# A change to a kernel

A Trainium2 kernel in raw Bass. Each change is traced through the code before it is run; then its result is given, and at the end why.

## The inputs

From the reference program:

~~~python
kernel_name = 'mk_flamingo_gated_d4_seqx_r4_e1ae16'
~~~

The reference program's inputs, by name, type and shape:

~~~text
x: float32 [8, 256, 256]
ctx_1024: float32 [8, 77, 256]
mask_BxS2_bf1: bool [8, 77]
g_xattn: float32 [4]
g_ffn: float32 [4]
L0_xattn_fm_w: float32 [16, 16]
L0_xattn_fm_b: float32 [16]
L0_xattn_fc_w: float32 [256, 512]
L0_xattn_fc_b: float32 [256]
L0_ffn_weight: float32 [256, 256]
L1_xattn_Wq: float32 [256, 256]
L1_xattn_bq: float32 [256]
L1_xattn_Wk: float32 [256, 256]
L1_xattn_bk: float32 [256]
L1_xattn_Wv: float32 [256, 256]
L1_xattn_bv: float32 [256]
L1_ffn_W1: float32 [1024, 256]
L1_ffn_b1: float32 [1024]
L1_ffn_W2: float32 [256, 1024]
L1_ffn_b2: float32 [256]
L2_xattn_wq_w: float32 [256, 256]
L2_xattn_wq_b: float32 [256]
L2_xattn_wk_w: float32 [256, 256]
L2_xattn_wk_b: float32 [256]
L2_xattn_wv_w: float32 [256, 256]
L2_xattn_wv_b: float32 [256]
L2_xattn_wo_w: float32 [256, 256]
L2_xattn_wo_b: float32 [256]
L2_ffn_router_w: float32 [8, 256]
L2_ffn_w1: float32 [8, 256, 1024]
L2_ffn_w2: float32 [8, 1024, 256]
L3_xattn_W1: float32 [256, 256]
L3_xattn_b1: float32 [256]
L3_xattn_W2: float32 [256, 256]
L3_xattn_b2: float32 [256]
L3_xattn_gamma: float32 [256]
L3_xattn_beta: float32 [256]
L3_ffn_weights: float32 [256, 256]
L3_ffn_scale: float32 [256]
L3_ffn_bias: float32 [256]
~~~

## The kernel

This version passes the check below. Parts that the changes do not touch are left out, as marked.

~~~python
B, S, D = 8, 256, 256
P = 128
CH = D // P
TT = B * S // P
TB = S // P
KEYS = 77
NK = B * KEYS
HALF = NK // 2
HEADS = 16
HG = 4
GR = HEADS // HG
GK = HG * KEYS
FF = 4 * D
E = 8
# ... lines 15 to 17 left out
PAIRS = B // 2
ITEMS = 2 * GR
BIG = 1e38
MAGIC = 12582912.0
QB = 127.0
EPS_Q = 1e-5
def build(nc, a, out, phases=8):
# ... lines 25 to 31 left out
    AX = mybir.AxisListType
    ctx = ExitStack()
    with ctx:
        def sb(name, shape, dt=f32):
            return ctx.enter_context(nc.sbuf_tensor(name, shape, dt))
        def sem(name):
            return ctx.enter_context(nc.semaphore(name))
        seeds = []
        def counted(name):
            s = sem(name)
            seeds.append(s)
            return Share(s, 0)
# ... lines 44 to 46 left out
            def past(self, n):
                return n + (self.base + 1)
        def shared(name, per_phase):
            s, base, out = counted(name).sem, 0, {}
            for n, k in per_phase.items():
                out[n] = Share(s, base)
                base += k
            return out
        class Chain:
            def __init__(self, eng, s, base=0):
                self.eng, self.s, self.base, self.n = eng, s, base, 0
            def step(self, ins):
                self.n += 1
                ins.then_inc(self.s.sem, 1)
            def settle(self):
                self.eng.wait_ge(self.s.sem, self.s.past(self.base + self.n))
            def link(self, ins):
                self.step(ins)
                self.settle()
        def apart(eng):
            eng.sem_inc(s_apart, 1)
        x = sb("x", [P, TT, D])
        xkeep = sb("xkeep", [P, TT, D])
        experts = sb("experts", [P, 2 * E * CH * FF])
        EW = CH * FF
# ... lines 72 to 88 left out
        tern1 = arena(EW // 2).bitcast(bf16).rearrange("p (c n) -> p c n", c=CH)
        tern2 = arena(EW // 2).bitcast(bf16).rearrange("p (c n) -> p c n", c=FF // P)
        kall = arena(GR * NK).rearrange("p (g n) -> p g n", g=GR)
        vall = arena(B * HEADS * 33, KEYS)
        kb = [arena(GR * GK).rearrange("p (g n) -> p g n", g=GR) for _ in range(2)]
        pr = [arena(TB * GK).rearrange("p (t n) -> p t n", t=TB) for _ in range(2)]
        dd = [arena(TB * GK).rearrange("p (t n) -> p t n", t=TB) for _ in range(2)]
        fmw = arena(2 * P).rearrange("p (g n) -> p g n", g=2)
        b1bc = arena(FF)
        b2bc = arena(D)
# ... lines 99 to 104 stand in the diff
        stage1 = xkeep[:, 0:8, :].rearrange("p t d -> p (t d)")
        stage2 = xkeep[:, 8:16, :].rearrange("p t d -> p (t d)")
        ident = sb("ident", [P, P])
        identb = sb("identb", [P, P], bf16)
        ones = sb("ones", [P, P])
        ctxT = sb("ctxT", [P, CH, NK])
        ctxn = sb("ctxn", [KEYS, B, D])
        xn = [sb(f"xn{i}", [P, TB, D]) for i in range(2)]
        xnT = [sb(f"xnT{i}", [P, CH, S]) for i in range(2)]
        wk = [sb(f"wk{i}", [P, 4, S]) for i in range(2)]
        pt = [sb(f"pt{i}", [KEYS, HG * S]) for i in range(2)]
        oT = [xkeep[:, 8 + 4 * i:12 + 4 * i, :] for i in range(2)]
        row0 = sb("row0", [P, P])
        rows = sb("rows", [1, 3, D])
        cols = sb("cols", [P, 16])
        gates = sb("gates", [P, 2 * 4])
        graw = sb("graw", [P, 2 * 4])
        st = [sb(f"st{i}", [P, TB, 6]) for i in range(2)]
# ... lines 123 to 128 stand in the diff
        rden = [sb(f"rden{i}", [P, 8]) for i in range(2)]
        mx = [sb(f"mx{i}", [P, 8]) for i in range(2)]
        hsel = sb("hsel", [P, 4 + 8])
        mrow8 = sb("mrow8", [P, NK], u8)
        mrow = arena(NK)
        mcol = sb("mcol", [P, B])
        wstat = sb("wstat", [P, 8])
        w3a, w3b, w3f = (xkeep[:, 2 * k:2 * k + 2, :] for k in range(3))
# ... lines 137 to 155 left out
        ps = [ctx.enter_context(nc.psum_tensor(f"ps{i}", [P, 2, 512], f32)) for i in range(4)]
        def bank(i):
            return ps[i // 2][:, i % 2, :]
        xs_d = nc.dram_tensor("expert_in", [MT * P, D], f32).ap()
        ys_d = nc.dram_tensor("expert_out", [MT * P, D], f32).ap()
        L = (0, 1, 2, 3, 4, 5, 6, 7, 8)
        SC = B * GR
        NORMS = (0, 1, 2, 3, 4, 5, 7, 8)
        s_x = sem("s_x")
        s_ctx = sem("s_ctx")
# ... lines 166 to 172 stand in the diff
        s_set = counted("s_set")
        s_setp = counted("s_setp")
        s_ctp = counted("s_ctp")
        s_cta = counted("s_cta")
        s_gate = counted("s_gate")
        stat = shared("stat", {n: TT for n in NORMS})
        rstd = shared("rstd", {n: B for n in NORMS})
        nrm = shared("nrm", {n: B for n in NORMS})
        xtp = shared("xtp", {n: B for n in NORMS})
        xts = shared("xts", {n: B for n in NORMS})
        done = shared("done", {n: 0 if n == 5 else TT for n in L})
        pool = shared("pool", {n: B for n in NORMS})
        dve = shared("dve", {n: TT for n in NORMS})
        act = shared("act", {0: SC, 2: B, 4: SC, 7: B})
        prep_p = {n: counted(f"prep_p{n}") for n in (0, 2, 3, 4)}
        prep_a = {n: counted(f"prep_a{n}") for n in (0, 2, 4)}
# ... lines 189 to 195 stand in the diff
        sc_d = counted("sc_d")
        tk_s = counted("tk_s")
        ex_s = shared("ex_s", {0: SC, 2: B, 4: SC, 7: B})
        pt_p = shared("pt_p", {0: SC, 2: B, 4: SC, 7: B})
        pt_s = shared("pt_s", {0: SC, 2: B, 4: SC, 7: B})
        pv_p = shared("pv_p", {0: SC, 2: B, 4: SC, 7: B})
        o_s = shared("o_s", {0: SC, 4: SC})
        ot_p = shared("ot_p", {0: SC, 4: SC // 2})
        ot_s = shared("ot_s", {0: SC, 4: SC // 2})
        f_p = shared("f_p", {n: TT for n in (0, 1, 3, 4, 8)})
        g_s = counted("g_s")
        hq_s = counted("hq_s")
        ht_p = counted("ht_p")
        ht_s = counted("ht_s")
        h_p = counted("h_p")
        h_b = counted("h_b")
        h_r = counted("h_r")
# ... lines 213 to 218 stand in the diff
        rt_v = counted("rt_v")
        rt_a = counted("rt_a")
        rt_p = counted("rt_p")
        routed = counted("routed")
        s_zero = sem("s_zero")
# ... lines 224 to 226 left out
        s_ga = [sem(f"s_ga{u}") for u in range(PAIRS)]
# ... lines 228 to 246 left out
        rt_m = counted("rt_m")
        rt_i = counted("rt_i")
        rt_c = counted("rt_c")
        cmb = counted("cmb")
        dvx = {n: counted(f"dvx{n}") for n in (2, 3, 7, 8)}
# ... lines 252 to 257 stand in the diff
        def _(sp):
            for s in seeds:
                sp.sem_inc(s, 1)
            sp.sem_inc(s_seeded, 1)
            xv = a["x"].rearrange("b (t p) d -> p (b t) d", p=P)
# ... lines 263 to 276 left out
            sp.dma_start(b1bc, a["bb1"].partition_broadcast(P)).then_inc(s_w[3], 16)
            sp.dma_start(b2bc, a["bb2"].partition_broadcast(P)).then_inc(s_w[3], 16)
# ... lines 279 to 283 left out
            if phases >= 3:
                sp.wait_ge(done[0].sem, done[0].past(TT))
                sp.dma_start(stage2.rearrange("p (c n) -> p c n", c=FF // P),
                             a["bw2"].rearrange("(c p) n -> p c n", p=P)).then_inc(s_w[3], 16)
            sp.wait_ge(s_setp.sem, s_setp.past(3))
            if phases >= 5:
                sp.dma_start(xs_d.rearrange("(j p) d -> p j d", p=P),
                             zeros.unsqueeze(1).broadcast_to([P, MT, D])).then_inc(s_zero, 16)
            if phases >= 6:
# ... lines 293 to 313 left out
                def load(j, u, k):
                    sp.dma_start(xsb[u], xs_d[bass.ds(j * P, P), :]).then_inc(s_ld[u], 16)
                def store(j, u):
                    sp.wait_ge(m_ys.sem, m_ys.past(j + 1))
                    sp.dma_start(ys_d[bass.ds(j * P, P), :], ysb[u]).then_inc(s_st[u].sem, 16)
# ... lines 319 to 329 left out
            if last == 8:
                for b in range(B):
                    sp.wait_ge(done[8].sem, done[8].past(TB * (b + 1)))
                    sp.dma_start(out[b].rearrange("(t p) d -> p t d", p=P), x[:, TB * b:TB * b + TB, :]).then_inc(s_out, 16)
                sp.wait_ge(s_out, 16 * B)
            else:
                sp.wait_ge(done[last].sem, done[last].past(TT))
# ... lines 337 to 339 left out
        def _(gp):
            gp.wait_ge(s_seeded, 1)
            def ln_rstd(n, bb, eps, per=2, src=None, at=0):
                for p in range(2):
                    gp.wait_ge(stat[n].sem, stat[n].past(4 * bb + 2 * p + 2))
                    gp.wait_ge(nrm[n].sem, nrm[n].past(2 * bb))
                    apart(gp)
                    nc.gpsimd.tensor_scalar(rs[p][:, :], mv[p][:, :, 1], eps, None, ALU.add).then_inc(pool[n].sem, 1)
                    gp.wait_ge(pool[n].sem, pool[n].past(2 * bb + p + 1))
                    nc.gpsimd.tensor_tensor(rs[p][:, :], rs[p][:, :], mhalf[:, :], ALU.pow).then_inc(rstd[n].sem, 1)
# ... lines 350 to 355 stand in the diff
                    if not (isinstance(bb, int) and bb == 0):
                        gp.wait_ge(sc_p[n].sem, sc_p[n].past(ITEMS * bb - 1 + p))
                    dst = kb[p].rearrange("p g (h k) -> p g h k", h=HG)
                    if n == 0:
                        src = kall[:, :, bass.ds(b * KEYS, KEYS)].unsqueeze(2).broadcast_to([P, GR, HG, KEYS])
                        sel = hsel[:, 0:4].unsqueeze(1).unsqueeze(3).broadcast_to([P, GR, HG, KEYS])
                        nc.gpsimd.tensor_tensor(dst, src, sel, ALU.mult).then_inc(kb_s[n].sem, 1)
# ... lines 363 to 369 left out
            def biased(n, bb):
                gp.wait_ge(nrm[n].sem, nrm[n].past(2 * bb + 2))
                rows4 = x[:, bass.ds(4 * bb, 4), :]
                nc.gpsimd.tensor_tensor(rows4, rows4, gb[:, n // 4:n // 4 + 1, :].broadcast_to([P, 4, D]), ALU.add
                                        ).then_inc(xb_s[n].sem, 1)
            def heads(n, bb, ahead):
                if n == 0:
                    biased(n, bb)
                if n == 4:
                    for i in range(ITEMS):
                        u = i % 2
                        gp.wait_ge(tk_s.sem, tk_s.past(ITEMS * bb + i + 1))
# ... lines 382 to 393 left out
            gp.wait_ge(prep_a[0].sem, prep_a[0].past(8))
            gp.wait_ge(s_cst, 8 * 16)
            gp.wait_ge(s_setp.sem, s_setp.past(2))
            ln_rstd(0, 0, 1e-5)
            heads_keys(0, 0)
            gp.wait_ge(s_set.sem, s_set.past(5))
            with gp.Fori(0, PAIRS - 1) as bb:
                heads(0, bb, True)
            heads(0, PAIRS - 1, False)
            if phases >= 1:
                with pairs(gp) as bb:
                    ln_rstd(1, bb, 1e-5)
            if phases >= 2:
# ... lines 407 to 414 stand in the diff
                heads_keys(4, 0)
                with gp.Fori(0, PAIRS - 1) as bb:
                    heads(4, bb, True)
                heads(4, PAIRS - 1, False)
            if phases >= 5:
                with pairs(gp) as bb:
                    ln_rstd(5, bb, 1e-5)
                gp.wait_ge(routed.sem, routed.past(1))
                gp.wait_ge(keep_s.sem, keep_s.past(B))
                gp.wait_ge(s_zero, 16)
                for t in range(TT):
                    for k in range(2):
                        gp.indirect_dma_start(xs_d, bass.IndirectOffsetOnAxis(ap=slot[:, k, t:t + 1], axis=0),
                                              xkeep[:, t, :], None).then_inc(s_sc, 16)
            if phases >= 6:
                gp.wait_ge(m_y.sem, m_y.past(MT))
                for u in range(3):
                    gp.wait_ge(s_st[u].sem, s_st[u].past(MT // 3 * 16))
# ... lines 433 to 437 left out
            if phases >= 7:
                with pairs(gp) as bb:
                    ln_rstd(7, bb, 1e-5)
                    for k in range(2):
                        for p in range(2):
                            gp.wait_ge(v2_s.sem, v2_s.past(4 * bb + 2 * k + p + 1))
# ... lines 444 to 446 left out
                            gp.wait_ge(r2_a.sem, r2_a.past(4 * bb + 2 * k + p + 1))
                            nc.gpsimd.tensor_tensor(rs[p][:, :], rs[p][:, :], mhalf[:, :], ALU.pow).then_inc(r2_s.sem, 1)
# ... lines 449 to 452 left out
        def _(ac):
            ac.wait_ge(s_seeded, 1)
            def copy(dst, src):
                return nc.scalar.activation(dst, src, ACT.Copy)
# ... lines 457 to 468 left out
            for j in range(2 * GR):
                ac.wait_ge(prep_p[0].sem, prep_p[0].past(j + 1))
                nc.scalar.activation(kall[:, j // 2, (j % 2) * HALF:(j % 2 + 1) * HALF], bank(j)[:, 0:HALF], ACT.Exp,
                                     bias=cols[:, 0:1]).then_inc(prep_a[0].sem, 1)
            def queries(n, bb):
                for p in range(2):
# ... lines 475 to 478 left out
                    else:
                        for m in range(CH):
                            nc.scalar.activation(wk[p][:, m, :], bank(2 + p)[:, m * S:(m + 1) * S], ACT.Identity,
                                                 bias=cols[:, 12 + m:13 + m], scale=-0.25).then_inc(q_s[n].sem, 1)
            def heads(n, bb, ahead):
# ... lines 484 to 486 left out
                for s in range(ITEMS + 3 + lag):
# ... lines 488 to 495 left out
                    if 0 <= i < ITEMS:
                        u = i % 2
                        row = pr[u]
                        if top:
# ... lines 500 to 504 left out
                            nc.scalar.activation(row[:, :, :], row[:, :, :], ACT.Exp,
                                                 scale=mcol[:, bass.ds(2 * bb + u, 1)]).then_inc(ex_s[n].sem, 1)
# ... lines 507 to 510 left out
                    if 0 <= i < ITEMS:
                        ac.wait_ge(pt_p[n].sem, pt_p[n].past(ITEMS * bb + i + 1))
                        ac.wait_ge(pv_p[n].sem, pv_p[n].past(ITEMS * bb + max(i - 1, 0)))
                        nc.scalar.activation(pt[i % 2][:, :].rearrange("p (u n) -> p u n", u=2), ps[2][0:KEYS, :, :],
                                             ACT.Copy).then_inc(pt_s[n].sem, 1)
                    i = s - 3 - lag
                    if 0 <= i < ITEMS and (not top or i // 2 % 2):
                        k = ITEMS * bb + i if not top else ITEMS // 2 * bb + i // 4 * 2 + i % 2
                        ac.wait_ge(ot_p[n].sem, ot_p[n].past(k + 1))
                        if i < 4:
                            ac.wait_ge(f_p[n].sem, f_p[n].past(4 * bb))
                        copy(oT[i % 2][:, i // 4 if top else i // 2, :], bank(7)[:, 0:S]).then_inc(ot_s[n].sem, 1)
# ... lines 523 to 527 left out
            def single(n, bb, vscale):
                for p in range(2):
                    ac.wait_ge(sc_r[n].sem, sc_r[n].past(2 * bb + p + 1))
                    nc.scalar.activation(pr[p][:, :, 0:KEYS], pr[p][:, :, 0:KEYS], ACT.Exp,
                                         scale=1.0 / 16).then_inc(ex_s[n].sem, 1)
                for p in range(2):
                    ac.wait_ge(pt_p[n].sem, pt_p[n].past(2 * bb + p + 1))
                    ac.wait_ge(pv_p[n].sem, pv_p[n].past(2 * bb))
                    copy(pt[p][:, 0:S], bank(6 + p)[0:KEYS, 0:S]).then_inc(pt_s[n].sem, 1)
            if phases >= 1:
                ac.wait_ge(done[0].sem, done[0].past(TT))
                with pairs(ac) as bb:
                    turned(1, bb, f_p[1], 4)
            if phases >= 2:
                ac.wait_ge(done[1].sem, done[1].past(TT))
                for j in range(4):
                    ac.wait_ge(prep_p[2].sem, prep_p[2].past(j + 1))
                    nc.scalar.activation(kall[:, j // 2, (j % 2) * HALF:(j % 2 + 1) * HALF], bank(j)[:, 0:HALF],
                                         ACT.Identity, bias=cols[:, 3 + j // 2:4 + j // 2]).then_inc(prep_a[2].sem, 1)
                with pairs(ac) as bb:
                    turned(2, bb, q_p[2], 2)
                    for p in range(2):
                        ac.wait_ge(q_p[2].sem, q_p[2].past(2 * bb + p + 1))
                        ac.wait_ge(sc_p[2].sem, sc_p[2].past(2 * bb))
                        for m in range(CH):
                            nc.scalar.activation(wk[p][:, m, :], bank(2 + p)[:, m * S:(m + 1) * S], ACT.Identity,
                                                 bias=cols[:, 1 + m:2 + m]).then_inc(q_s[2].sem, 1)
# ... lines 555 to 582 stand in the diff
                ac.wait_ge(s_set.sem, s_set.past(3))
                for j in range(4):
                    ac.wait_ge(prep_p[4].sem, prep_p[4].past(j + 1))
                    nc.scalar.activation(kall[:, j // 2, (j % 2) * HALF:(j % 2 + 1) * HALF], bank(j)[:, 0:HALF],
                                         ACT.Identity, bias=cols[:, 7 + j // 2:8 + j // 2]).then_inc(prep_a[4].sem, 1)
                ac.wait_ge(prep_v[4].sem, prep_v[4].past(7))
# ... lines 589 to 593 left out
            if phases >= 5:
                ac.wait_ge(done[4].sem, done[4].past(TT))
                with pairs(ac) as bb:
                    for p in range(2):
                        ac.wait_ge(nrm[5].sem, nrm[5].past(2 * bb + p + 1))
                        copy(xkeep[:, bass.ds(4 * bb + 2 * p, 2), :], xn[p][:, :, :]).then_inc(keep_s.sem, 1)
# ... lines 600 to 602 left out
            if phases >= 6:
                ac.wait_ge(routed.sem, routed.past(1))
                def gelu(j):
                    ac.wait_ge(m_h.sem, m_h.past(j + 1))
                    ac.wait_ge(m_tp.sem, m_tp.past(j))
                    nc.scalar.activation(hid[:, :, :].rearrange("p (v c) s -> p v (c s)", v=2), ps[0][:, :, :],
                                         ACT.Gelu).then_inc(m_g.sem, 1)
                def result(j, u, k):
                    ac.wait_ge(m_y.sem, m_y.past(j + 1))
                    ac.wait_ge(s_st[u].sem, s_st[u].past(16 * k))
                    copy(ysb[u], bank(4)[:, 0:D]).then_inc(m_ys.sem, 1)
# ... lines 614 to 623 left out
            if phases >= 7:
                ac.wait_ge(done[6].sem, done[6].past(TT))
                with pairs(ac) as bb:
# ... lines 627 to 631 left out
                    for p in range(2):
                        ac.wait_ge(h7_p.sem, h7_p.past(2 * bb + p + 1))
                        ac.wait_ge(f7_p.sem, f7_p.past(2 * bb))
                        for m in range(CH):
                            ins = nc.scalar.activation(wk[p][:, m, :], bank(2 + p)[:, m * S:(m + 1) * S], ACT.Relu,
                                                       bias=cols[:, 9 + m:10 + m])
# ... lines 638 to 643 left out
        def _(ve):
# ... lines 645 to 663 left out
            def ln(n, bb, used):
                ln_stats(n, bb)
                ln_rows(n, bb, used)
            def residual(n, bb, p, t, src, factor):
                row = x[:, 4 * bb + 2 * p + t, :]
# ... lines 669 to 778 left out
            def single_soft(n, bb, p):
# ... lines 780 to 784 left out
                nc.vector.tensor_tensor(pr[p][:, :, 0:KEYS], sv, mx[p][:, 0:TB].unsqueeze(2)
                                        .broadcast_to([P, TB, KEYS]), ALU.subtract).then_inc(sc_r[n].sem, 1)
            def single_sum(n, bb, p):
                ve.wait_ge(ex_s[n].sem, ex_s[n].past(2 * bb + p + 1))
                nc.vector.tensor_reduce(rden[p][:, 0:TB], pr[p][:, :, 0:KEYS], AX.X, ALU.add).then_inc(s_rd[n].sem, 1)
                ve.wait_ge(s_rd[n].sem, s_rd[n].past(2 * (2 * bb + p) + 1))
                nc.vector.reciprocal(rden[p][:, TB:2 * TB], rden[p][:, 0:TB]).then_inc(s_rd[n].sem, 1)
                ve.wait_ge(s_rd[n].sem, s_rd[n].past(2 * (2 * bb + p) + 2))
            if phases >= 2:
                ve.wait_ge(done[1].sem, done[1].past(TT))
                for j in range(4):
                    ve.wait_ge(prep_p[2].sem, prep_p[2].past(4 + j + 1))
                    nc.vector.tensor_copy(vall[:, j * 512:(j + 1) * 512], bank(4 + j)[0:KEYS, :]).then_inc(prep_v[2].sem, 1)
                with pairs(ve) as bb:
# ... lines 799 to 801 left out
                    for p in range(2):
                        single_sum(2, bb, p)
                        nc.vector.tensor_scalar(rden[p][:, 4:4 + TB], rden[p][:, TB:2 * TB], gates[:, 1:2], None,
                                                ALU.mult).then_inc(dvx[2].sem, 1)
                    ve.wait_ge(dvx[2].sem, dvx[2].past(2 * bb + 2))
# ... lines 807 to 810 left out
            if phases >= 3:
                ve.wait_ge(done[2].sem, done[2].past(TT))
                ve.wait_ge(s_w[3], 4 * 16)
                c3 = Chain(ve, prep_v[3])
                for k, (stg, tern) in enumerate(((stage1, tern1), (stage2, tern2))):
# ... lines 816 to 819 left out
                    c3.link(nc.vector.tensor_scalar(wstat[:, 2 + k:3 + k], bank(k)[:, 0:1], 1.0 / (D * FF), EPS_Q,
                                                    ALU.mult, ALU.max))
                    c3.link(nc.vector.tensor_scalar(wstat[:, 4 + k:5 + k], wstat[:, 2 + k:3 + k], 0.5, None, ALU.mult))
                    c3.link(nc.vector.tensor_scalar(wstat[:, 6 + k:7 + k], wstat[:, 2 + k:3 + k], -0.5, None, ALU.mult))
                    c3.link(nc.vector.tensor_scalar(tmp, stg, wstat[:, 4 + k:5 + k], None, ALU.is_gt))
                    c3.link(nc.vector.scalar_tensor_tensor(tv, stg, wstat[:, 6 + k:7 + k], tmp, ALU.is_lt, ALU.subtract))
                    c3.link(nc.vector.tensor_scalar(wstat[:, 4 + k:5 + k], wstat[:, 2 + k:3 + k], -1.0 / QB, None,
# ... lines 827 to 887 stand in the diff
                c4 = Chain(ve, prep_v[4])
                v2 = vall[:, 0:B * HEADS * 17].rearrange("p (b h e) -> p b h e", b=B, h=HEADS)
                c4.link(nc.vector.tensor_copy(mrow, mrow8[:, :]))
                c4.link(nc.vector.tensor_reduce(mcol[:, :], mrow.rearrange("p (b k) -> p b k", b=B), AX.X, ALU.max))
                c4.link(nc.vector.tensor_scalar(mcol[:, :], mcol[:, :], -1.0, None, ALU.mult))
                c4.link(nc.vector.tensor_scalar(mrow, mrow, -BIG, BIG, ALU.mult, ALU.add))
                c4.link(nc.vector.tensor_scalar(cols[:, 12:14], cols[:, 5:7], -0.25, None, ALU.mult))
# ... lines 895 to 906 left out
            if phases >= 5:
                ve.wait_ge(done[4].sem, done[4].past(TT))
                with pairs(ve) as bb:
# ... lines 910 to 925 left out
                    for p in range(2):
                        ve.wait_ge(rt_i.sem, rt_i.past(4 * bb + 2 * p + 2))
                        nc.vector.tensor_copy(topv[:, bass.ds(4 * bb + 2 * p, 2), :], m8[p][:, 0:2, 0:2]).then_inc(rt_c.sem, 1)
# ... lines 929 to 1016 left out
            if phases >= 7:
# ... lines 1018 to 1022 left out
                with pairs(ve) as bb:
                    ln(7, bb, xtp[7])
                    ch = Chain(ve, dvx[7], N7 * bb)
# ... lines 1026 to 1066 left out
            if phases >= 8:
# ... lines 1068 to 1071 left out
                with pairs(ve) as bb:
                    ln(8, bb, xtp[8])
                    ch = Chain(ve, dvx[8], 12 * bb)
# ... lines 1075 to 1083 left out
        def _(pe):
# ... lines 1085 to 1271 left out
            if phases >= 2:
                pe.wait_ge(done[1].sem, done[1].past(TT))
# ... lines 1274 to 1277 left out
                pe.wait_ge(prep_v[2].sem, prep_v[2].past(4))
                with pairs(pe) as bb:
                    turn(2, bb)
                    for p in range(2):
                        pe.wait_ge(xts[2].sem, xts[2].past(2 * bb + p + 1))
                        for m in range(CH):
                            for c in range(CH):
                                ins = nc.tensor.matmul(bank(2 + p)[:, m * S:(m + 1) * S], w1q[:, c, m * P:(m + 1) * P],
                                                       xnT[p][:, c, :], start=c == 0, stop=c == CH - 1)
                        ins.then_inc(q_p[2].sem, 1)
                    single(2, bb, kall, lambda b: vall[:, bass.ds(b * D, D)])
            if phases >= 3:
                pe.wait_ge(done[2].sem, done[2].past(TT))
                for k in range(2):
                    pe.wait_ge(prep_v[3].sem, prep_v[3].past(1 + 7 * k))
# ... lines 1293 to 1338 stand in the diff
                keys(4, w2k)
                values(4, w2v, 1)
                pe.wait_ge(prep_a[4].sem, prep_a[4].past(4))
                pe.wait_ge(prep_v[4].sem, prep_v[4].past(10))
                turn_ahead(4, 0)
                queries(4, 0)
                with pe.Fori(0, PAIRS - 1) as bb:
                    heads(4, bb, True)
                heads(4, PAIRS - 1, False)
            if phases >= 5:
                pe.wait_ge(done[4].sem, done[4].past(TT))
                pe.wait_ge(s_w[5], 16)
                with pairs(pe) as bb:
                    for p in range(2):
                        pe.wait_ge(nrm[5].sem, nrm[5].past(2 * bb + p + 1))
                        pe.wait_ge(xts[5].sem, xts[5].past(2 * bb))
# ... lines 1355 to 1358 left out
                        ins.then_inc(xtp[5].sem, 1)
                    for p in range(2):
                        pe.wait_ge(xts[5].sem, xts[5].past(2 * bb + p + 1))
# ... lines 1362 to 1371 left out
            if phases >= 6:
                pe.wait_ge(routed.sem, routed.past(1))
                pe.wait_ge(s_we, 2 * E * 16)
# ... lines 1375 to 1464 left out
def kernel(**inputs):
# ... lines 1466 to 1510 left out
    for key, v in given.items():
        v = np.ascontiguousarray(v)
        arrays["in_" + key] = v
        aps[key] = nc.dram_tensor("in_" + key, v.shape, mybir.dt.from_np(v.dtype), kind="ExternalInput").ap()
    res = nc.dram_tensor("out_0", (B, S, D), mybir.dt.float32, kind="ExternalOutput").ap()
    build(nc, aps, res, PHASES)
    r = run_bass_kernel_spmd(nc, [arrays], core_ids=[0])
    return r.results[0]["out_0"]
PHASES = 8
~~~

## The check

Each version is built for the chip and then run in the instruction-level simulator with its race detector on. The run must end, and the outputs must be finite and agree with the reference within bounds. A version can fail by a data race, a semaphore race, a deadlock, NaN or inf, wrong values, a read of memory that it has not written, or a refusal by the build. The simulator fills memory that was never written with NaN and refuses most reads of bytes that still belong to an earlier tile. The race detector takes semaphore waits and drains, with what follows from them, as order. Queue order serves between TensorE's matmuls and transposes, except in the row-tile case below; on another engine it does not order a compute instruction's write after an earlier compute instruction's read, whatever the distance. It also counts as data races, when nothing orders them, two engines on one PSUM bank and 32-partition quadrant, reads included; two matmuls from different row tiles of one tiling mode into one bank and quadrant; and two Pool instructions in which different Q7 cores both read or both write the same 16 partitions, the cores being counted from each operand's start partition. A wait on an engine's compute instruction covers its earlier compute instructions. Most reads of SBUF or PSUM bytes last written under another tensor's name are refused, padding included.

## Change 1, to the kernel above

~~~diff
--- before.py
+++ after.py
@@ -99,6 +99,7 @@
         osb = [arena(TB * P).rearrange("p (t n) -> p t n", t=TB) for _ in range(2)]
         xkeep_tmp = kall[:, :, :].rearrange("p g n -> p (g n)")
         vtmp = xkeep_tmp[:, 0:EW]
+        hmag = [xkeep[:, 4 * u:4 * u + 4, :].rearrange("p t d -> p (t d)") for u in range(2)]
         kb0, kb1 = (k[:, :, :].rearrange("p g n -> p (g n)") for k in kb)
         xq = [k[:, 0:S].bitcast(bf16).rearrange("p (t d) -> p t d", t=TB) for k in (kb0, kb1)]
         hq = [k[:, S:S + FF // 2].bitcast(bf16) for k in (kb0, kb1)]
@@ -123,6 +124,7 @@
         mv = [sb(f"mv{i}", [P, TB, 2]) for i in range(2)]
         rs = [sb(f"rs{i}", [P, TB]) for i in range(2)]
         mhalf = sb("mhalf", [P, TB])
+        mone = sb("mone", [P, TB])
         sm = sb("sm", [P, 2, 4, 8])
         m8 = [sb(f"m8{i}", [P, 8, 8]) for i in range(2)]
         m8b = [sb(f"m8b{i}", [P, 8, 8]) for i in range(2)]
@@ -166,7 +168,6 @@
         s_cst = sem("s_cst")
         s_w = {n: sem(f"s_w{n}") for n in (0, 1, 2, 3, 4, 5, 7)}
         s_we = sem("s_we")
-        s_wl = [sem(f"s_wl{e}") for e in range(E)]
         s_out = sem("s_out")
         s_seeded = sem("s_seeded")
         s_apart = sem("s_apart")
@@ -189,7 +190,7 @@
         prep_v = {n: counted(f"prep_v{n}") for n in (0, 1, 2, 3, 4)}
         q_p = shared("q_p", {0: B, 2: B, 4: B, 7: B})
         q_s = shared("q_s", {0: B, 2: 2 * B, 3: B, 4: 2 * B, 7: B})
-        xb_s = shared("xb_s", {0: PAIRS, 4: PAIRS})
+        xb_s = shared("xb_s", {0: PAIRS, 3: B, 4: PAIRS})
         kb_s = shared("kb_s", {0: B, 4: B})
         sc_p = shared("sc_p", {0: SC, 2: B, 4: SC, 7: B})
         sc_r = shared("sc_r", {0: SC, 2: B, 4: SC, 7: B})
@@ -213,6 +214,12 @@
         s_ab = counted("s_ab")
         tk_r = counted("tk_r")
         h_z = counted("h_z")
+        q_m = counted("q_m")
+        q_c = counted("q_c")
+        q_r = counted("q_r")
+        h_m = counted("h_m")
+        h_c = counted("h_c")
+        h_w = counted("h_w")
         s_rd = shared("s_rd", {0: SC, 2: 2 * B, 4: SC, 7: 2 * B})
         keep_s = counted("keep_s")
         lg_p = counted("lg_p")
@@ -252,6 +259,16 @@
         block = ctx.enter_context(nc.Block())
         def pairs(eng):
             return eng.Fori(0, PAIRS)
+        def least(n):
+            return max(n, 0) if isinstance(n, int) else n
+        def bit_steps(eng, step):
+            for k in range(-4, 3):
+                step(0, k)
+            with eng.Fori(0, 2) as r:
+                for k in range(3, 7):
+                    step(r, k)
+            for k in range(11, TT + 3):
+                step(0, k)
         def late(n):
             return E * EW + n * EW
         @block.sync
@@ -350,6 +367,7 @@
             nc.gpsimd.memset(ones[:, :], 1.0).then_inc(s_setp.sem, 1)
             nc.gpsimd.memset(mhalf[:, :], -0.5).then_inc(s_setp.sem, 1)
             nc.gpsimd.memset(zeros, 0.0).then_inc(s_setp.sem, 1)
+            nc.gpsimd.memset(mone[:, :], -1.0).then_inc(s_setp.sem, 1)
             def heads_keys(n, bb):
                 for p in range(2):
                     b = 2 * bb + p
@@ -407,8 +425,43 @@
                 with pairs(gp) as bb:
                     ln_rstd(2, bb, 1e-5)
             if phases >= 3:
-                with pairs(gp) as bb:
-                    ln_rstd(3, bb, 1e-5)
+                gp.wait_ge(s_setp.sem, s_setp.past(4))
+                gp.wait_ge(prep_v[3].sem, prep_v[3].past(16))
+                def bit_rstd(b, p):
+                    gp.wait_ge(stat[3].sem, stat[3].past(2 * b + 2))
+                    apart(gp)
+                    nc.gpsimd.tensor_scalar(rs[p][:, :], mv[p][:, :, 1], 1e-5, None, ALU.add).then_inc(pool[3].sem, 1)
+                    gp.wait_ge(pool[3].sem, pool[3].past(b + 1))
+                    nc.gpsimd.tensor_tensor(rs[p][:, :], rs[p][:, :], mhalf[:, :], ALU.pow).then_inc(rstd[3].sem, 1)
+                def bit_scales(b, p):
+                    big, fac = sm[:, p, 0, 0:TB], sm[:, p, 1, 0:TB]
+                    gp.wait_ge(q_m.sem, q_m.past(b + 1))
+                    apart(gp)
+                    nc.gpsimd.tensor_scalar(fac, big, EPS_Q, 1.0 / QB, ALU.max, ALU.mult).then_inc(q_c.sem, 1)
+                    nc.gpsimd.tensor_scalar(big, big, EPS_Q, wstat[:, 4:5], ALU.max, ALU.mult).then_inc(q_r.sem, 1)
+                    gp.wait_ge(q_c.sem, q_c.past(b + 1))
+                    nc.gpsimd.tensor_tensor(fac, fac, mone[:, :], ALU.pow).then_inc(q_r.sem, 1)
+                    gp.wait_ge(nrm[3].sem, nrm[3].past(b + 1))
+                    two = x[:, bass.ds(2 * b, 2), :]
+                    nc.gpsimd.tensor_tensor(two, two, b2bc.unsqueeze(1).broadcast_to([P, TB, D]), ALU.add
+                                            ).then_inc(xb_s[3].sem, 1)
+                def bit_hidden(t, u):
+                    big, fac = sm[:, u % 2, 2, u // 2:u // 2 + 1], sm[:, u % 2, 3, u // 2:u // 2 + 1]
+                    gp.wait_ge(h_m.sem, h_m.past(t + 1))
+                    apart(gp)
+                    nc.gpsimd.tensor_scalar(fac, big, EPS_Q, 1.0 / QB, ALU.max, ALU.mult).then_inc(h_c.sem, 1)
+                    nc.gpsimd.tensor_scalar(big, big, EPS_Q, wstat[:, 5:6], ALU.max, ALU.mult).then_inc(h_w.sem, 1)
+                    gp.wait_ge(h_c.sem, h_c.past(t + 1))
+                    nc.gpsimd.tensor_tensor(fac, fac, mone[:, 0:1], ALU.pow).then_inc(h_r.sem, 1)
+                def bit_step(r, k):
+                    t = 4 * r + k
+                    if 1 <= k < TT + 1:
+                        bit_hidden(t - 1, (k - 1) % 4)
+                    if k % 2 == 0 and (k + 4) // 2 < B:
+                        bit_rstd(2 * r + (k + 4) // 2, (k + 4) // 2 % 2)
+                    if k % 2 and (k + 3) // 2 < B:
+                        bit_scales(2 * r + (k + 3) // 2, (k + 3) // 2 % 2)
+                bit_steps(gp, bit_step)
             if phases >= 4:
                 gp.wait_ge(prep_a[4].sem, prep_a[4].past(4))
                 ln_rstd(4, 0, 1e-5)
@@ -555,28 +608,29 @@
                     single(2, bb, 1)
             if phases >= 3:
                 ac.wait_ge(done[2].sem, done[2].past(TT))
-                with pairs(ac) as bb:
-                    for p in range(2):
-                        ac.wait_ge(xtp[3].sem, xtp[3].past(2 * bb + p + 1))
-                        ac.wait_ge(h_p.sem, h_p.past(4 * bb))
-                        copy(xnT[p][:, 0, :].bitcast(bf16), bank(4 + 3 * p)[:, 0:S].bitcast(bf16)).then_inc(xts[3].sem, 1)
-                    for s in range(4 + 2):
-                        if s < 4:
-                            ac.wait_ge(h_b.sem, h_b.past(4 * bb + s + 1))
-                            hrow = wk[s % 2][:, :, :].rearrange("p c s -> p (c s)")
-                            nc.scalar.activation(hrow, hrow, ACT.Gelu).then_inc(g_s.sem, 1)
-                        if 1 <= s < 5:
-                            u = s - 1
-                            ac.wait_ge(h_r.sem, h_r.past(4 * bb + u + 1))
-                            hrow = wk[u % 2][:, :, :].rearrange("p c s -> p (c s)")
-                            nc.scalar.activation(hrow, hrow, ACT.Copy, scale=sm[:, u % 2, 3, u // 2:u // 2 + 1],
-                                                 bias=MAGIC).then_inc(hq_s.sem, 1)
-                        if s >= 2:
-                            u = s - 2
-                            ac.wait_ge(ht_p.sem, ht_p.past(4 * bb + u + 1))
-                            ac.wait_ge(f_p[3].sem, f_p[3].past(4 * bb + max(u - 1, 0)))
-                            copy(pr[u % 2].rearrange("p t n -> p (t n)")[:, 0:512].bitcast(bf16),
-                                 bank(5).bitcast(bf16)).then_inc(ht_s.sem, 1)
+                def bit_step(r, k):
+                    t, b, p = 4 * r + k, 2 * r + (k + 1) // 2, (k + 1) // 2 % 2
+                    if k % 2 and (k + 1) // 2 < B and k >= -1:
+                        ac.wait_ge(xtp[3].sem, xtp[3].past(b + 1))
+                        ac.wait_ge(h_p.sem, h_p.past(least(2 * b - 2)))
+                        copy(xnT[p][:, 0, :].bitcast(bf16), bank(4)[:, 0:S].bitcast(bf16)).then_inc(xts[3].sem, 1)
+                    if 0 <= k < TT:
+                        ac.wait_ge(h_b.sem, h_b.past(t + 1))
+                        hrow = wk[k % 2][:, :, :].rearrange("p c s -> p (c s)")
+                        nc.scalar.activation(hrow, hrow, ACT.Gelu).then_inc(g_s.sem, 1)
+                    if 1 <= k < TT + 1:
+                        u = (k - 1) % 4
+                        ac.wait_ge(h_r.sem, h_r.past(t))
+                        ac.wait_ge(h_z.sem, h_z.past(least(t - 2)))
+                        hrow = wk[u % 2][:, :, :].rearrange("p c s -> p (c s)")
+                        nc.scalar.activation(hmag[u % 2], hrow, ACT.Copy, scale=sm[:, u % 2, 3, u // 2:u // 2 + 1],
+                                             bias=MAGIC).then_inc(hq_s.sem, 1)
+                    if 2 <= k < TT + 2:
+                        ac.wait_ge(ht_p.sem, ht_p.past(t - 1))
+                        ac.wait_ge(f_p[3].sem, f_p[3].past(least(t - 3)))
+                        copy(pr[k % 2].rearrange("p t n -> p (t n)")[:, 0:512].bitcast(bf16),
+                             bank(5).bitcast(bf16)).then_inc(ht_s.sem, 1)
+                bit_steps(ac, bit_step)
             if phases >= 4:
                 ac.wait_ge(done[3].sem, done[3].past(TT))
                 ac.wait_ge(s_w[4], 5 * 16)
@@ -827,61 +881,70 @@
                                                     ALU.mult))
                 c3.link(nc.vector.tensor_tensor(wstat[:, 5:6], wstat[:, 5:6], gates[:, 5:6], ALU.mult))
                 c3.link(nc.vector.tensor_scalar(b2bc, b2bc, gates[:, 5:6], None, ALU.mult))
-                N3 = 2 * (6) + 4 * 6
-                with pairs(ve) as bb:
-                    ln(3, bb, xtp[3])
-                    ch = Chain(ve, dvx[3], N3 * bb)
-                    for p in range(2):
-                        ve.wait_ge(nrm[3].sem, nrm[3].past(2 * bb + p + 1))
-                        ch.link(nc.vector.tensor_reduce(sm[:, p, 0, 0:TB], xn[p][:, :, :], AX.X, ALU.max,
-                                                        apply_absolute_value=True))
-                        ch.link(nc.vector.tensor_scalar(sm[:, p, 0, 0:TB], sm[:, p, 0, 0:TB], EPS_Q, None, ALU.max))
-                        ch.link(nc.vector.reciprocal(sm[:, p, 1, 0:TB], sm[:, p, 0, 0:TB]))
-                        ch.link(nc.vector.tensor_scalar(sm[:, p, 1, 0:TB], sm[:, p, 1, 0:TB], QB, None, ALU.mult))
-                        ch.step(nc.vector.tensor_scalar(sm[:, p, 0, 0:TB], sm[:, p, 0, 0:TB], wstat[:, 4:5], None,
-                                                        ALU.mult))
-                        for t in range(TB):
-                            ins = nc.vector.tensor_scalar(xn[p][:, t, :], xn[p][:, t, :], sm[:, p, 1, t:t + 1], MAGIC,
-                                                          ALU.mult, ALU.add)
-                        ch.link(ins)
-                        nc.vector.tensor_scalar(xq[p][:, :, :], xn[p][:, :, :], MAGIC, QB, ALU.subtract, ALU.min
-                                                ).then_inc(q_s[3].sem, 1)
-                    for s in range(4 + 2):
-                        if s < 4:
-                            u = s
-                            ve.wait_ge(h_p.sem, h_p.past(4 * bb + u + 1))
-                            if u >= 2:
-                                pass
-                            ve.wait_ge(h_z.sem, h_z.past(4 * bb + max(u - 1, 0)))
-                            hrow = wk[u % 2][:, :, :].rearrange("p (v c) s -> p v (c s)", v=2)
-                            nc.vector.scalar_tensor_tensor(hrow, ps[u % 2][:, :, :], sm[:, u // 2, 0, u % 2:u % 2 + 1],
-                                                           b1bc.rearrange("p (v n) -> p v n", v=2),
-                                                           ALU.mult, ALU.add).then_inc(h_b.sem, 1)
-                        if 1 <= s < 5:
-                            u = s - 1
-                            k = slice(u // 2, u // 2 + 1)
-                            ve.wait_ge(g_s.sem, g_s.past(4 * bb + u + 1))
-                            hrow = wk[u % 2][:, :, :].rearrange("p c s -> p (c s)")
-                            ch.link(nc.vector.tensor_reduce(sm[:, u % 2, 2, k], hrow, AX.X, ALU.max,
-                                                            apply_absolute_value=True))
-                            ch.link(nc.vector.tensor_scalar(sm[:, u % 2, 2, k], sm[:, u % 2, 2, k], EPS_Q, None, ALU.max))
-                            ch.link(nc.vector.reciprocal(sm[:, u % 2, 3, k], sm[:, u % 2, 2, k]))
-                            ch.link(nc.vector.tensor_scalar(sm[:, u % 2, 3, k], sm[:, u % 2, 3, k], QB, None, ALU.mult))
-                            ch.link(nc.vector.tensor_scalar(sm[:, u % 2, 2, k], sm[:, u % 2, 2, k], wstat[:, 5:6], None,
-                                                            ALU.mult))
-                            ve.sem_inc(h_r.sem, 1)
-                            ve.wait_ge(hq_s.sem, hq_s.past(4 * bb + u + 1))
-                            ve.wait_ge(ht_p.sem, ht_p.past(4 * bb + max(u - 1, 0)))
-                            nc.vector.tensor_scalar(hq[u % 2], hrow, MAGIC, QB, ALU.subtract, ALU.min).then_inc(h_z.sem, 1)
-                        if s >= 2:
-                            u = s - 2
-                            k = slice(u // 2, u // 2 + 1)
-                            ve.wait_ge(f_p[3].sem, f_p[3].past(4 * bb + u + 1))
-                            row = x[:, 4 * bb + u, :]
-                            ch.link(nc.vector.scalar_tensor_tensor(row, bank(6 + u % 2)[:, 0:D], sm[:, u % 2, 2, k], row,
-                                                                   ALU.mult, ALU.add))
-                            nc.vector.tensor_tensor(row, row, b2bc, ALU.add).then_inc(done[3].sem, 1)
-                    assert ch.n == N3, ch.n
+                def bit_stats(b, p):
+                    for t in range(TB):
+                        nc.vector.bn_stats(st[p][:, t, :], x[:, 2 * b + t, :]).then_inc(dve[3].sem, 1)
+                    ve.wait_ge(dve[3].sem, dve[3].past(2 * b + 2))
+                    apart(ve)
+                    for t in range(TB):
+                        nc.vector.bn_aggr(mv[p][:, t, :], st[p][:, t, :]).then_inc(stat[3].sem, 1)
+                def bit_rows(b, p):
+                    ve.wait_ge(rstd[3].sem, rstd[3].past(b + 1))
+                    for t in range(TB):
+                        ins = nc.vector.tensor_scalar(xn[p][:, t, :], x[:, 2 * b + t, :], mv[p][:, t, 0:1],
+                                                      rs[p][:, t:t + 1], ALU.subtract, ALU.mult)
+                    ins.then_inc(nrm[3].sem, 1)
+                    ve.wait_ge(nrm[3].sem, nrm[3].past(b + 1))
+                    nc.vector.tensor_reduce(sm[:, p, 0, 0:TB], xn[p][:, :, :], AX.X, ALU.max,
+                                            apply_absolute_value=True).then_inc(q_m.sem, 1)
+                def bit_quant(b, p):
+                    ve.wait_ge(q_r.sem, q_r.past(2 * b + 2))
+                    for t in range(TB):
+                        ins = nc.vector.tensor_scalar(xn[p][:, t, :], xn[p][:, t, :], sm[:, p, 1, t:t + 1], MAGIC,
+                                                      ALU.mult, ALU.add)
+                    ins.then_inc(dvx[3].sem, 1)
+                    ve.wait_ge(dvx[3].sem, dvx[3].past(b + 1))
+                    ve.wait_ge(xtp[3].sem, xtp[3].past(least(b - 1)))
+                    nc.vector.tensor_scalar(xq[p][:, :, :], xn[p][:, :, :], MAGIC, QB, ALU.subtract, ALU.min
+                                            ).then_inc(q_s[3].sem, 1)
+                def bit_step(r, k):
+                    t = 4 * r + k
+                    if 0 <= k < TT:
+                        u = k % 4
+                        ve.wait_ge(h_p.sem, h_p.past(t + 1))
+                        ve.wait_ge(hq_s.sem, hq_s.past(least(t - 1)))
+                        hrow = wk[u % 2][:, :, :].rearrange("p (v c) s -> p v (c s)", v=2)
+                        nc.vector.scalar_tensor_tensor(hrow, ps[u % 2][:, :, :], sm[:, u // 2, 0, u % 2:u % 2 + 1],
+                                                       b1bc.rearrange("p (v n) -> p v n", v=2),
+                                                       ALU.mult, ALU.add).then_inc(h_b.sem, 1)
+                    if 1 <= k < TT + 1:
+                        u = (k - 1) % 4
+                        ve.wait_ge(g_s.sem, g_s.past(t))
+                        nc.vector.tensor_reduce(sm[:, u % 2, 2, u // 2:u // 2 + 1],
+                                                wk[u % 2][:, :, :].rearrange("p c s -> p (c s)"), AX.X, ALU.max,
+                                                apply_absolute_value=True).then_inc(h_m.sem, 1)
+                    if k % 2 == 0:
+                        if -2 <= k and (k + 2) // 2 < B:
+                            bit_quant(2 * r + (k + 2) // 2, (k + 2) // 2 % 2)
+                        if (k + 4) // 2 < B:
+                            bit_stats(2 * r + (k + 4) // 2, (k + 4) // 2 % 2)
+                    elif (k + 3) // 2 < B:
+                        bit_rows(2 * r + (k + 3) // 2, (k + 3) // 2 % 2)
+                    if k >= 3:
+                        u = (k - 3) % 4
+                        ve.wait_ge(f_p[3].sem, f_p[3].past(t - 2))
+                        ve.wait_ge(h_w.sem, h_w.past(t - 2))
+                        ve.wait_ge(xb_s[3].sem, xb_s[3].past(2 * r + (k - 3) // 2 + 1))
+                        row = x[:, t - 3, :]
+                        nc.vector.scalar_tensor_tensor(row, bank(6 + u % 2)[:, 0:D], sm[:, u % 2, 2, u // 2:u // 2 + 1],
+                                                       row, ALU.mult, ALU.add).then_inc(done[3].sem, 1)
+                    if 1 <= k < TT + 1:
+                        u = (k - 1) % 4
+                        ve.wait_ge(hq_s.sem, hq_s.past(t))
+                        ve.wait_ge(ht_p.sem, ht_p.past(least(t - 2)))
+                        nc.vector.tensor_scalar(hq[u % 2], hmag[u % 2], MAGIC, QB, ALU.subtract, ALU.min
+                                                ).then_inc(h_z.sem, 1)
+                bit_steps(ve, bit_step)
             if phases >= 4:
                 ve.wait_ge(done[3].sem, done[3].past(TT))
                 ve.wait_ge(s_w[4], 5 * 16)
@@ -1293,46 +1356,47 @@
                     nc.tensor.matmul(bank(k)[:, 0:1], ones[:, :], wstat[:, k:k + 1], start=True,
                                      stop=True).then_inc(prep_p[3].sem, 1)
                 pe.wait_ge(prep_v[3].sem, prep_v[3].past(16))
-                with pairs(pe) as bb:
-                    for p in range(2):
-                        pe.wait_ge(q_s[3].sem, q_s[3].past(2 * bb + p + 1))
-                        pe.wait_ge(done[3].sem, done[3].past(4 * bb))
-                        tb = bank(4 + 3 * p).bitcast(bf16)
+                def bit_step(r, k):
+                    t = 4 * r + k
+                    if k >= 3:
+                        u = (k - 3) % 4
+                        pe.wait_ge(ht_s.sem, ht_s.past(t - 2))
+                        pe.wait_ge(done[3].sem, done[3].past(least(t - 4)))
+                        hT = pr[u % 2].rearrange("p t n -> p (t n)")[:, 0:512].bitcast(bf16)
+                        for j in range(FF // P):
+                            ins = nc.tensor.matmul(bank(6 + u % 2)[:, 0:D], hT[:, j * P:(j + 1) * P],
+                                                   tern2[:, j, :], start=j == 0, stop=j == FF // P - 1)
+                        ins.then_inc(f_p[3].sem, 1)
+                    if 2 <= k < TT + 2:
+                        pe.wait_ge(h_z.sem, h_z.past(t - 1))
+                        pe.wait_ge(ht_s.sem, ht_s.past(t - 2))
+                        tb = bank(5).bitcast(bf16)
+                        for j in range(FF // P):
+                            ins = nc.tensor.transpose(tb[:, j * P:(j + 1) * P], hq[k % 2][:, j * P:(j + 1) * P],
+                                                      identb[:, :])
+                        ins.then_inc(ht_p.sem, 1)
+                    if -1 <= k < TT - 1:
+                        u = (k + 1) % 4
+                        pe.wait_ge(xts[3].sem, xts[3].past(2 * r + (k + 1) // 2 + 1))
+                        pe.wait_ge(h_b.sem, h_b.past(least(t)))
+                        xT = xnT[u // 2][:, 0, :].bitcast(bf16).rearrange("p (c s) -> p c s", c=CH)
+                        for v in range(2):
+                            for c in range(CH):
+                                ins = nc.tensor.matmul(ps[u % 2][:, v, :], xT[:, c, (u % 2) * P:(u % 2 + 1) * P],
+                                                       tern1[:, c, v * 512:(v + 1) * 512], start=c == 0,
+                                                       stop=c == CH - 1)
+                        ins.then_inc(h_p.sem, 1)
+                    if k % 2 == 0 and -2 <= k and (k + 2) // 2 < B:
+                        b, p = 2 * r + (k + 2) // 2, (k + 2) // 2 % 2
+                        pe.wait_ge(q_s[3].sem, q_s[3].past(b + 1))
+                        pe.wait_ge(xts[3].sem, xts[3].past(b))
+                        tb = bank(4).bitcast(bf16)
                         for c in range(CH):
-                            for t in range(TB):
-                                ins = nc.tensor.transpose(tb[:, c * S + t * P:c * S + (t + 1) * P],
-                                                          xq[p][:, t, c * P:(c + 1) * P], identb[:, :])
+                            for q in range(TB):
+                                ins = nc.tensor.transpose(tb[:, c * S + q * P:c * S + (q + 1) * P],
+                                                          xq[p][:, q, c * P:(c + 1) * P], identb[:, :])
                         ins.then_inc(xtp[3].sem, 1)
-                    for s in range(4 + 2):
-                        if s < 4:
-                            u = s
-                            pe.wait_ge(xts[3].sem, xts[3].past(2 * bb + u // 2 + 1))
-                            pe.wait_ge(h_b.sem, h_b.past(4 * bb + max(u - 1, 0)))
-                            xT = xnT[u // 2][:, 0, :].bitcast(bf16).rearrange("p (c s) -> p c s", c=CH)
-                            for v in range(2):
-                                for c in range(CH):
-                                    ins = nc.tensor.matmul(ps[u % 2][:, v, :], xT[:, c, (u % 2) * P:(u % 2 + 1) * P],
-                                                           tern1[:, c, v * 512:(v + 1) * 512], start=c == 0,
-                                                           stop=c == CH - 1)
-                            ins.then_inc(h_p.sem, 1)
-                        if 1 <= s < 5:
-                            u = s - 1
-                            pe.wait_ge(h_z.sem, h_z.past(4 * bb + u + 1))
-                            pe.wait_ge(ht_s.sem, ht_s.past(4 * bb + u))
-                            tb = bank(5).bitcast(bf16)
-                            for k in range(FF // P):
-                                ins = nc.tensor.transpose(tb[:, k * P:(k + 1) * P], hq[u % 2][:, k * P:(k + 1) * P],
-                                                          identb[:, :])
-                            ins.then_inc(ht_p.sem, 1)
-                        if s >= 2:
-                            u = s - 2
-                            pe.wait_ge(ht_s.sem, ht_s.past(4 * bb + u + 1))
-                            pe.wait_ge(done[3].sem, done[3].past(4 * bb + max(u - 1, 0)))
-                            hT = pr[u % 2].rearrange("p t n -> p (t n)")[:, 0:512].bitcast(bf16)
-                            for k in range(FF // P):
-                                ins = nc.tensor.matmul(bank(6 + u % 2)[:, 0:D], hT[:, k * P:(k + 1) * P],
-                                                       tern2[:, k, :], start=k == 0, stop=k == FF // P - 1)
-                            ins.then_inc(f_p[3].sem, 1)
+                bit_steps(pe, bit_step)
             if phases >= 4:
                 pe.wait_ge(done[3].sem, done[3].past(TT))
                 pe.wait_ge(s_w[4], 5 * 16)
~~~

### Trace

1. Hunks in order.
   - `hmag`: two [P, 1024] views of `xkeep` rows 0-3 and 4-7.
   - `mone`: new [P, TB] tile, 8 bytes per partition.
   - `s_wl` (8 semaphores) removed.
   - `xb_s` gains a phase 3 share of B.
   - Six new counted semaphores: `q_m, q_c, q_r, h_m, h_c, h_w`.
   - `least` and `bit_steps`: k from -4 to 2 with r=0, a Fori of 2 trips with k 3..6, then k 11..18.
   - Pool: `mone` memset, and a phase 3 body (`bit_rstd`, `bit_scales`, `bit_hidden`).
   - ScalarE, VectorE and TensorE phase 3 bodies rewritten. Bank 7 is no longer used for the x transpose, only bank 4.

2. Loop arithmetic. Is every t from -4 to 18 covered once? `t = 4*r + k`: the Fori of 2 gives 3..6 and 7..10, then 11..18. In the loop the guards use k alone: k=3..6 satisfies `0 <= k < TT`, and `(k+4)//2` is at most 5 < 8. For r=1, k=6 the batch is 2+5=7, inside B. The tail starts with k=11: `(11+3)//2 = 7` runs rows of b=7; k=12 gives stats index 8, skipped. Stats for b=7 came at t=10. Parities `k % 2`, `k % 4` and b mod 2 are unchanged by adding 4r and 2r. Counts close.

3. `least(n)`: for a Fori value it returns the expression unclamped. At k=3, r=0, `least(t-4)` is -1, so the wait is `past(-1) = -1 + base + 1`, which equals base. For `done[3]` the base is 48, already reached. The lowest other case is `least(t-3)` = 0. Does a register wait with an offset of -1 misbehave? `4*r + 3 - 4 + 49 = 4*r + 48`, positive. This closes.

4. Semaphore count: eight removed, six added. Are `s_wl` uses left? The diff removes the declaration alone; any use would sit in left-out lines, and printed expert waits use `s_we` with `2 * E * 16`. No printed use remains. `stat[3]` totals 2 per b = 16 = TT; `rstd`, `nrm`, `pool`, `xtp` and `xts` take 8 = B. `dve[3]` is 16. `done[3]` is 16, one per row. `q_s[3]` is 8. `xb_s` order is 0:4, 3:8, 4:4; phase 4 starts at base 12, met only if phase 3 gives 8: `bit_scales` runs for b=0..7, giving 8. `h_r` is now incremented by Pool once per t. `q_r` gets 2 per b, `fac` pow and `big` both.

5. `s_setp` past(4): memsets run `ones`, `mhalf`, `zeros`, then `mone`. Earlier waits use `past(2)` and SP uses `past(3)` for `zeros`. Is `zeros` the third and `mone` the fourth? `ones`, `mhalf`, `zeros` are printed contiguous and each increments by 1; `mone` fourth. Consistent with the passing SP wait.

6. `prep_v[3].past(16)`: does Pool see `wstat[:,4:6]` and scaled `b2bc`? Per k the chain count is 7 (`past(1 + 7*k)`), plus two links at the end: TensorE waits the same 16 before using tern tiles. The last link is `b2bc`, with `settle` in order. Closed. VectorE itself settled those.

7. Stats on VectorE. `bit_stats(b,p)` at k=2b-4 writes `st[p]` and `mv[p]`. Prior reader of `mv[p]`: `bit_rows(b-2)` on VectorE at step 2b-7, its `nrm` waited on there. Prior Pool reader of `mv[p]`: `bit_rstd(b-2)`, whose `rstd` VectorE waited on in rows. `st[p]` old reader is `bn_aggr` of b-2, whose `stat` increment Pool waited for before `rstd`. Closed.
   `rs[p]` write by Pool at `bit_rstd(b)`: old reader is `bit_rows(b-2)`. Pool waits `stat[3]` of b, posted by VectorE instructions later than those rows; a wait on an engine's instruction covers earlier ones. Closed. First trip: `mv[0]` from phase 2 was likewise finished before `done[2]`, waited by VectorE.

8. Rows: `xn[p]` writing for b at step 2b-3; prior reader is `bit_quant(b-2)`'s `xq` write at step 2b-6, VectorE reading `xn[p]`. Write after read on VectorE is not ordered by queue. `rstd[3].past(b+1)` comes after Pool waited `stat` of b, issued at 2b-4, after quant(b-2) at 2b-6. A wait on that `bn_aggr` covers the quant. Closed.
   `sm[:,p,0,:]` and `sm[:,p,1,:]`: the reduce at rows(b) overwrites slot 0 of parity p. The last readers of slot 0 for b-2 are the `h_b` instructions at t=2(b-2) and 2(b-2)+1, that is 2b-4 and 2b-3. Rows(b) run at k=2b-3, after the `h_b` at the same step. Is the `h_b` read of step 2b-3 ordered before the reduce write? Its completion must be waited on by VectorE. 9. Closing that question: after `h_b` at that step, `bit_rows` issues the `xn` `tensor_scalar` and waits on its own `nrm[3]` before the reduce. That wait covers the earlier `h_b`. Closed.

10. Pool `bit_scales(b, p)`, b=0: `big = sm[:, 0, 0, 0:2]`, `fac = sm[:, 0, 1, 0:2]`. After `q_m` reaches 2, three instructions follow:
    - I1 reads `big`, writes `fac`, `.then_inc(q_c.sem, 1)`.
    - I2 reads `big` and writes `big`, `.then_inc(q_r.sem, 1)`.
    - Only then `gp.wait_ge(q_c.sem, q_c.past(b + 1))`, then I3, the pow on `fac`.
    
    Is I2's write of `big` ordered after I1's read of `big`? Both are Pool instructions on the same bytes. The only statements between them are none: the `q_c` wait comes after I2 has been issued, and `apart(gp)` stands before I1. The check does not take queue order on Pool as ordering a write after an earlier read. The Trainium skill's GPSIMD page also says that completion does not hold back the next Pool instruction, each core starting N+1 when its share of N is done. That page describes a per-core order for a core's own partitions, so silicon values may be right, but the detector's rule as given asks for a wait or drain. This suspicion stays open and leads to a failure.

11. How does the passing code treat the same shape? The removed VectorE body linked every use of `sm[:, p, 0]` before rewriting it in place: the reciprocal reading slot 0 is a `ch.link`, and the slot 0 multiply comes two links later. The old `h_b` write of `wk` also waits `h_z`, VectorE's own semaphore, for an earlier VectorE read. The new pair lacks any such wait, so nothing elsewhere lends the order.

12. `bit_hidden(t, u)`, t=0: the same pair on `sm[:, 0, 2, 0:1]`. I1 reads `big` with `h_c`, I2 rewrites `big` with `h_w`, and the `h_c` wait is after I2. The same open read-then-write, sixteen times.

13. Remaining places. VectorE `h_b(t)` rewrites `wk[t%2]`: old readers are the max reduce of t-2 and ScalarE's magic copy of t-2. The wait `hq_s.past(t-1)` covers the ScalarE copy, which came after `h_r`, hence after `h_m` of the reduce. Closed.
    `hmag[u%2]` write of t-1 waits `h_z.past(t-2)`, the `hq` instruction of t-3, its old reader. Closed. At first, `hmag` lies on `xkeep` rows 0-7, which `stage1` used in preparation; ScalarE reaches it only after `h_r`, behind VectorE's chain. Closed.

14. `hq[u%2]` write waits `ht_p.past(t-2)`, the transposes of t-3. `xq[p]` waits `xtp.past(b-1)`, the transposes of b-2. Bank 4 is rewritten by TensorE after `xts.past(b)`, that is b-1 evacuated. `xnT[p]` waits `h_p.past(2b-2)`, the matmuls of b-2. Bank 5 waits `ht_s.past(t-2)`. Bank 6 or 7 for t-3 waits `done.past(t-4)`, the residual of t-5, same bank. `pr[k%2]` waits `f_p.past(t-3)`, the matmuls of t-4. All closed.

15. Is there a cycle? At step t VectorE needs `h_p(t+1)`, issued by TensorE at step t-1, and `f_p(t-2)`, issued at step t after `ht_s(t-2)`, which ScalarE posts at step t-1 from transposes of TensorE step t-1. Those need `h_z(t-2)`, posted by VectorE at step t-2. `bit_quant(b)` at step 2b-2 needs Pool's scales of step 2b-3, which need `nrm` of the same step. At t=18 the drain works: VectorE waits `f_p(16)` and `h_w(16)`, both due. No cycle. The last residual brings `done[3]` to 16.

16. Values and operands. `fac` is max(big, 1e-5)/127 raised to -1, equal to 127/max. `big` becomes max times `wstat`. The row gets `b2bc` first, then the product; residual waits `xb_s` for its b. `bit_scales` writes `x` only after `nrm`, which follows both the stats and rows reads. Pow uses a Pool `tensor_tensor`, as `ln_rstd` does with `mhalf`. All operands are in SBUF.

17. Weighing. The first fault met is the unwaited Pool pair in `bit_scales(0, 0)`: I1 reads `sm[:, 0, 0, 0:2]` and I2 overwrites it, with the `q_c` wait one instruction too late. It is met on every schedule, and `bit_hidden` repeats it. Deadlock, wrong values and stale reads close in the other steps. The forecast is a refusal by the race detector for a data race.

Verdict before the run: it fails with a data race (chance of passing: 12 in 100).

### Result

The version passed the check.

## Why change 1 passed

A near version was refused by the build:

~~~text
AssertionError: tensor_scalar on nc.gpsimd: op0=max and op1=pow must each be one of bypass, add, subtract, mult, max, min, is_equal, is_gt, is_ge, is_le, is_lt, the Pool engine's TENSOR_SCALAR op set (neuron-cc: NCC_IXCG966 "Instruction engine check failed (Pool)"; a bit-vector op pair is a Vector-engine-only form there, NCC_IBIR766). not_equal and the bit-vector ops run on nc.vector.tensor_scalar; divide, pow, mod and abs_max on neither engine's tensor_scalar
  line 468, in _: bit_steps(gp, bit_step)
  line 266, in bit_steps: step(0, k)
  line 467, in bit_step: bit_scales(2 * r + (k + 3) // 2, (k + 3) // 2 % 2)
[cut]
~~~

From that version to this one (the hunks that bear on the fault; 4 others are left out):

~~~diff
--- before.py
+++ after.py
@@ -125,5 +125,5 @@
         rs = [sb(f"rs{i}", [P, TB]) for i in range(2)]
         mhalf = sb("mhalf", [P, TB])
-        qconst = sb("qconst", [P, TB])
+        mone = sb("mone", [P, TB])
         sm = sb("sm", [P, 2, 4, 8])
         m8 = [sb(f"m8{i}", [P, 8, 8]) for i in range(2)]
@@ -368,5 +368,5 @@
             nc.gpsimd.memset(mhalf[:, :], -0.5).then_inc(s_setp.sem, 1)
             nc.gpsimd.memset(zeros, 0.0).then_inc(s_setp.sem, 1)
-            nc.gpsimd.memset(qconst[:, :], QB).then_inc(s_setp.sem, 1)
+            nc.gpsimd.memset(mone[:, :], -1.0).then_inc(s_setp.sem, 1)
             def heads_keys(n, bb):
                 for p in range(2):
@@ -438,8 +438,8 @@
                     gp.wait_ge(q_m.sem, q_m.past(b + 1))
                     apart(gp)
-                    nc.gpsimd.tensor_scalar(fac, big, EPS_Q, -1.0, ALU.max, ALU.pow).then_inc(q_c.sem, 1)
+                    nc.gpsimd.tensor_scalar(fac, big, EPS_Q, 1.0 / QB, ALU.max, ALU.mult).then_inc(q_c.sem, 1)
                     nc.gpsimd.tensor_scalar(big, big, EPS_Q, wstat[:, 4:5], ALU.max, ALU.mult).then_inc(q_r.sem, 1)
                     gp.wait_ge(q_c.sem, q_c.past(b + 1))
-                    nc.gpsimd.tensor_tensor(fac, fac, qconst[:, :], ALU.mult).then_inc(q_r.sem, 1)
+                    nc.gpsimd.tensor_tensor(fac, fac, mone[:, :], ALU.pow).then_inc(q_r.sem, 1)
                     gp.wait_ge(nrm[3].sem, nrm[3].past(b + 1))
                     two = x[:, bass.ds(2 * b, 2), :]
@@ -450,12 +450,8 @@
                     gp.wait_ge(h_m.sem, h_m.past(t + 1))
                     apart(gp)
-                    nc.gpsimd.tensor_scalar(fac, big, EPS_Q, -1.0, ALU.max, ALU.pow).then_inc(h_c.sem, 1)
+                    nc.gpsimd.tensor_scalar(fac, big, EPS_Q, 1.0 / QB, ALU.max, ALU.mult).then_inc(h_c.sem, 1)
                     nc.gpsimd.tensor_scalar(big, big, EPS_Q, wstat[:, 5:6], ALU.max, ALU.mult).then_inc(h_w.sem, 1)
                     gp.wait_ge(h_c.sem, h_c.past(t + 1))
-                    nc.gpsimd.tensor_tensor(fac, fac, qconst[:, 0:1], ALU.mult).then_inc(h_r.sem, 1)
-                    gp.wait_ge(hq_s.sem, hq_s.past(t + 1))
-                    gp.wait_ge(ht_p.sem, ht_p.past(least(t - 1)))
-                    apart(gp)
-                    nc.gpsimd.tensor_scalar(hq[u % 2], hmag[u % 2], MAGIC, QB, ALU.subtract, ALU.min).then_inc(h_z.sem, 1)
+                    nc.gpsimd.tensor_tensor(fac, fac, mone[:, 0:1], ALU.pow).then_inc(h_r.sem, 1)
                 def bit_step(r, k):
                     t = 4 * r + k
~~~

The easiest place to break was the Pool arithmetic. The near version wrote `tensor_scalar(fac, big, EPS_Q, -1.0, ALU.max, ALU.pow)`. Its message rejects `op0=max and op1=pow`, says pow belongs on neither engine's `tensor_scalar`, and points into `bit_scales`. This version uses `ALU.max, ALU.mult` there, both in the listed set. It raises `fac` to -1 with `tensor_tensor(fac, fac, mone[:, :], ALU.pow)`, the form `ln_rstd` already uses with `mhalf`. `mone` is written by the fourth counted memset, awaited by `s_setp.past(4)`. The scale stays 127/max: (max/127) to the power -1.

The other place is the adjacent pair on `big`: one instruction reads it into `fac`, the next rewrites it, and the `q_c` wait comes only afterwards. The run reported no race. The stated check says queue order does not order such a write outside TensorE. The GPSIMD page of the Trainium skill says that each core starts instruction N+1 after finishing its share of N. Both instructions cover the same partitions from the same start, so the core that rewrites a partition has already read it. No message gives the detector's reason. The same adjacency stood in the near version but never ran.

On a chip. No chip run of this version is shown, and a pass in the simulator leaves that open.

The trace in hindsight. Step 10 went wrong, and step 12 repeated it. It quoted "each core starting N+1 when its share of N is done", granted that the values may be right, then followed the general wording of the check, which step 17 took as certain on "every schedule". `big` and `fac` are both `sm[:, p, ...]` over all partitions, so each partition stays with one core. The printed operands show this. The wording of the check did point to a race, so a definite failure was arguable but not certain. Step 11's contrast with the old linked VectorE code does not show that the new pair needs a wait to pass.

Step 16 named the legal `tensor_tensor` pow but never tested `ALU.max, ALU.mult` against an op set, where the near version broke. No step visited the reuse of `sm` slot 2 by the `h_m` reduce: `g_s.past(t)` closes it, since that Gelu waited `h_b`, a VectorE instruction issued after the old residual read. The PSUM pairs `ps[u % 2]` were also unvisited; `h_b.past(least(t))` protects them.

To carry over. When arithmetic moves to Pool, check each `tensor_scalar` op pair against Pool's allowed set. For back-to-back Pool instructions on the same bytes, plan a wait or an explicit drain; that the same core handles each partition in both is no order in the check's wording.
